# A change to a kernel

A Trainium2 kernel in raw Bass. Each change is traced through the code before it is run; then its result is given, and at the end why.

## The inputs

The reference program's inputs, by name, type and shape:

~~~text
x: float32 [6250, 256]
src: int32 [100000]
dst: int32 [100000]
edge_weight: float32 [100000]
L0_mix_Wqkv: float32 [768, 256]
L0_mix_bqkv: float32 [768]
L0_mix_Wproj: float32 [256, 256]
L0_mix_bproj: float32 [256]
L0_mix_temperature: float32 [1, 8, 1, 1]
L0_ffn_gate_w: float32 [256, 16]
L0_ffn_gate_b: float32 [16]
L0_ffn_w1: float32 [16, 256, 512]
L0_ffn_b1: float32 [16, 512]
L0_ffn_w2: float32 [16, 512, 256]
L0_ffn_b2: float32 [16, 256]
L0_ffn_gamma: float32 [256]
L0_ffn_beta: float32 [256]
~~~

## The kernel

This version passes the check below. Parts that the changes do not touch are left out, as marked.

~~~python
from contextlib import ExitStack
import concourse.bass as bass
from concourse import mybir
ALU = mybir.AluOpType
ACT = mybir.ActivationFunctionType
AX = mybir.AxisListType
F32 = mybir.dt.float32
I32 = mybir.dt.int32
BF16 = mybir.dt.bfloat16
U32 = mybir.dt.uint32
P = 128
N = 6250
E = 100000
C = 256
H, D = 8, 32
X = 16
F = 512
FC = F // P
NT = 50
NP = NT * P
EB = 8
GB = 12
NBK = 49
CT = 16
NCH = 49
ET = NCH * CT
assert ET * P >= E and NBK * P >= N
NB = 104
NRB = NB * EB // 64
assert NRB * 64 == NB * EB
DUMMY = 1024 * P
SPREAD = (N - P) // (P - 1)
assert SPREAD * (P - 1) + P - 1 < N
CW = CT * P + P
WID = NBK * CT
TG = 112
NTG = WID // TG
assert TG * NTG == WID and TG % CT == 0
BEND = [7, 14, 21, 28, 35, 42, 47, 49]
OHA = 6
CAP = (ET + 4) * P
LW = DUMMY + NBK * CAP
ROWS = 1 << 16
assert (DUMMY + NBK * CAP) // P < ROWS and NBK * ROWS + ROWS < 1 << 24 and DUMMY // P >= 2 * (NB * EB // 2) + 128
BIG = 16384
DW = 48
NK = NBK
QB = 4
NQB = (NK + QB - 1) // QB
SKIP = 3
KE = 4
KP = (NK - SKIP) * KE
EP = 416
assert EP % 2 == 0 and 2 * EP <= NB * EB and 2 * EP * P >= E + NBK * (P - 1)
TILES = -(-E // P)
OCTS, QUADS, PAIRED = (-(-(TILES - k * NBK) // (k + 1)) * (k + 1) // 2 for k in (7, 3, 1))
assert OCTS % 4 == 0 and (QUADS - OCTS) % 2 == 0
FINS = (4, 2, 2, 2)
QP = KP + sum(FINS)
PERS = (9, 9)
ENT = 4 * NBK
SCALE = float(D) ** 0.25
EPS_N = 1e-12
EPS_LN = 1e-5
U = 5
NU = NT // U
R = NP + P
ZW = C + 4
FT = 113
FTL = FT + 4
assert FT >= (2 * NK * P + X * (P - 1)) // P and FT % 4 == 1
ZR = X * R + 20 * P
def unit_tiles(u):
    return min(U, NK - u * U)
def width(b):
    return min(QB, NK - QB * b)
def batch_of(c):
    return sum(c >= end for end in BEND)
def first_edge(z):
    if z >= 2 * NQB:
        return EP
    if z >= 2 * (NQB - 1):
        left = EP - QP - sum(PERS) * (NQB - 1)
        return EP - left + (z % 2) * (left // 2)
    return QP + sum(PERS) * (z // 2) + PERS[0] * (z % 2)
GAPS = 7
def gap_edges(z):
    first, n = first_edge(z), first_edge(z + 1) - first_edge(z)
    cut = [first + -(-i * n // GAPS) for i in range(GAPS + 1)]
    return [range(cut[i], cut[i + 1]) for i in range(GAPS)]
def finish_edges(i):
    return range(KP + sum(FINS[:i]), KP + sum(FINS[:i + 1]))
def pair_order():
    order = [("edge", e) for e in range(QP)]
    for z in range(2 * NQB):
        for i, gap in enumerate(gap_edges(z)):
            if i < 2 and z and z % 2 == 0:
                order.append(("proj", QB * (z // 2 - 1) + 2 * i))
            order += [("edge", e) for e in gap]
    order.append(("proj", NK - 1))
    return {what: i for i, what in enumerate(order)}
ORDER = pair_order()
PAIRS = len(ORDER)
def unit_edges(e):
    n = 4 if e < OCTS else 2 if e < QUADS else 1
    first = e - (e - (0 if e < OCTS else OCTS)) % n
    return range(first, first + n)
def sums(what, i):
    if what == "proj":
        return min(2, NK - i)
    if i != unit_edges(i)[-1]:
        return 0
    return 1 if i < PAIRED else 2
ADDS = [0]
for each in ORDER:
    ADDS.append(ADDS[-1] + sums(*each))
def banks():
    side, need, held, last, unit = {}, {}, [0, 0], 1, None
    for p, (what, i) in enumerate(ORDER):
        if what == "edge" and i != unit_edges(i)[0]:
            side[what, i] = unit
        else:
            last = 1 - (last if unit is None else unit)
            side[what, i] = last
            need[what, i] = held[last]
        held[side[what, i]] = ADDS[p + 1]
        if what == "edge":
            unit = None if sums(what, i) else side[what, i]
    return side, need
SIDE, OPEN = banks()
def program(nc, x, srcT, dstT, wT, wqkvT, bqkv, wprojT, bproj, temp, gate_w, gate_b, w1, b1T, w2, b2,
            gamma, beta, out):
    with ExitStack() as ctx:
        def sb(name, shape, dt=F32):
            return ctx.enter_context(nc.sbuf_tensor(name, shape, dt))
        def sem(name):
            return ctx.enter_context(nc.semaphore(name))
        def sems(name, n):
            return [sem(f"{name}{i}") for i in range(n)]
        ds = bass.ds
        def window(t, offset, dims):
            a = t
            return bass.AP(tensor=a.tensor, offset=a.offset + offset, ap=[list(a.ap[0])] + dims)
        xn_dram = nc.dram_tensor("xn_dram", [NK * P, C], F32).ap()
        rec_dram = nc.dram_tensor("rec_dram", [2 * LW, 1], I32).ap()
        sort_dram = nc.dram_tensor("sort_dram", [NCH * 2 * CW, 1], I32).ap()
        z_dram = nc.dram_tensor("z_dram", [ZR, ZW], F32).ap()
        sum_dram = [nc.dram_tensor(f"sum_dram{k}", [NP + P, C], F32).ap() for k in range(2)]
        acc = sb("acc", [P, NT, C])
        ident = sb("ident", [P, P])
        upper = sb("upper", [P, P])
        ones = sb("ones", [P, P])
        eps = sb("eps", [P, 1])
        gw = sb("gw", [P, 2, X])
        gb_b = sb("gb_b", [P, X])
        b1c = sb("b1c", [P, X * FC])
        iota16 = sb("iota16", [P, X])
        base16 = sb("base16", [P, X])
        mv = sb("mv", [P, NT, 2])
        rstd = sb("rstd", [P, NT])
        nbias = sb("nbias", [P, NT])
        beta_b = sb("beta_b", [P, C])
        tokU = sb("tokU", [P, U])
        idcol = sb("idcol", [P, U])
        df = sb("df", [P, U])
        ew = sb("ew", [P, U])
        wlow = sb("wlow", [P, U])
        wsum = sb("wsum", [P, U])
        wmask = sb("wmask", [P, 1])
        wslot = [sb(f"wslot{k}", [P, 1]) for k in range(4)]
        idxy = [sb(f"idxy{k}", [P, 1], I32) for k in range(4)]
        crun = sb("crun", [P, X])
        st = sb("st", [P, U, 6])
        std5 = sb("std5", [P, U])
        big = sb("big", [P, 2 * X * 1024])
        used = [0]
        def part(shape, dt=F32):
            n = 1
            for k in shape[1:]:
                n *= k
            a = big[:, used[0]:used[0] + n]
            used[0] += n
            if dt != F32:
                a = a.bitcast(dt)
            if len(shape) == 3:
                a = a.rearrange("p (a b) -> p a b", a=shape[1])
            if len(shape) == 4:
                a = a.rearrange("p (a b c) -> p a b c", a=shape[1], b=shape[2])
            return a
        wproj = part([P, 2, C])
        bproj_b = big[:, used[0]:used[0] + C]
        nrmq = part([P, NK, H])
        bprojE = part([P, C])
        bvT = part([P, 2])
        vmask = part([P, 1])
        blk = part([P, P])
        sel = part([P, 4, P])
        temp_b = part([P, H])
        fac = part([P, H])
        ssc = part([P, 2 * H])
        unsorted = big[:, used[0]:used[0] + 15 * P]
        assert 15 * P <= 3 * NB * EB
        dstA = part([P, NB * EB], I32)
        locA = part([P, NB * EB])
        wA = part([P, NB * EB])
        iotaP = part([P, P])
        either = used[0]
        wqkv = part([P, 2, 3 * C])
        bqkv_b = part([P, 2 * C])
        scratch0 = used[0]
        qkvb = part([P, C])
        sq = part([P, 2 * C])
        ss = part([P, 2 * H])
        nrm = part([P, H])
        rn = part([P, H])
        kd = [part([P, H, DW]) for _ in range(2)]
        KX = 1 + 2 * P
        kx = [part([P, 2, KX]) for _ in range(2)]
        vb = [part([P, C]) for _ in range(2)]
        kk0 = part([P, H, 16, D])
        over = used[0]
        used[0] = either
        fin = [part([P, 512]) for _ in range(2)]
        ling = [part([P, 386]) for _ in range(2)]
        selT = part([P, 4, P])
        m2T = [part([P, 4, P]) for _ in range(2)]
        m16 = [part([P, P]) for _ in range(2)]
        linT = [part([P, P]) for _ in range(2)]
        gram = [part([P, P]) for _ in range(2)]
        gvec = [part([P, 1]) for _ in range(2)]
        cvec = [part([P, 1]) for _ in range(2)]
        qfree = used[0]
        used[0] = either
        dterm = part([P, 512])
        rden = part([P, 512])
        qT = [part([P, 512]) for _ in range(2)]
        assert used[0] <= either + 2308
        used[0] = qfree
        sqq = [part([P, 512]) for _ in range(2)]
# ... lines 240 to 371 left out
        FTH = -(-FTL // 2)
# ... lines 373 to 386 left out
        bank = [ctx.enter_context(nc.psum_tensor(f"bank{k}", [P, 512], F32)) for k in range(4)]
        bqk = ctx.enter_context(nc.psum_tensor("bqk", [P, 1024], F32))
        b67 = ctx.enter_context(nc.psum_tensor("b67", [P, 1024], F32))
# ... lines 390 to 505 left out
        ZST = [16 * len(range(k, NU, 3)) for k in range(3)]
        ZSC = [sum(32 * unit_tiles(u) for u in range(k, NU, 3)) for k in range(3)]
# ... lines 508 to 528 left out
        s_csc = sem("s_csc")
        s_fn = sem("s_fn")
        s_gm = sem("s_gm")
        s_fo = sem("s_fo")
        s_ost = sem("s_ost")
        s_here = sem("s_here")
        NCONST = 30
        NFIRST = 21
        NCLOAD = 16 * 9
        block = ctx.enter_context(nc.Block())
        def load_group(u):
            return u if u < 2 else 1 + u // 2
        def unit_rows(table, u, n):
            return table[u * U * P:(u + 1) * U * P, :].rearrange("(p r) c -> p r c", r=U)[:, 0:n, :]
        @block.sync
        def _(sp):
            def load_x(i, k):
                u = 2 * i + k
                sp.dma_start(acc[:, ds(u * U, U), :],
                             x[ds(u * U * P, U * P), :].rearrange("(u p) c -> p u c", p=P)).then_inc(s_xin[k], 16)
            sp.dma_start(srcI, srcT).then_inc(s_etab, 16)
            sp.dma_start(dstI, dstT).then_inc(s_edw, 16)
            sp.dma_start(wE, wT).then_inc(s_edw, 16)
            load_x(0, 0)
            load_x(0, 1)
            sp.wait_ge(s_zero, 1)
            sp.dma_start(rec_dram[LW:LW + DUMMY, :].rearrange("(p r) o -> p (r o)", p=P),
                         zero[:, 0:DUMMY // P].bitcast(I32)).then_inc(s_rz, 16)
            sp.dma_start(sort_dram.rearrange("(n r) o -> n (r o)", r=CW)[:, CT * P:CW], zero[0:2 * NCH, 0:P].bitcast(I32)
                         ).then_inc(s_rz, 16)
            sp.dma_start(beta_b[:], beta.partition_broadcast(P)).then_inc(s_gb, 16)
            sp.wait_ge(s_const, NCONST)
            sp.dma_start(rec_dram[0:DUMMY, :].rearrange("(p r) o -> p (r o)", p=P), spread).then_inc(s_rz, 16)
            def store_sorted(c):
                sp.wait_ge(s_foldS, c + 1)
                sp.dma_start(sort_dram[c * 2 * CW:(c + 1) * 2 * CW, :].rearrange("(w r) o -> w (r o)", w=2)[:, 0:CT * P]
                             .rearrange("w (c s) -> w c s", c=CT),
                             permC[c % 2][0:32, :].bitcast(I32)).then_inc(s_sort[c % 2], 16)
            def store_xn(u):
                sp.wait_ge(s_xn, u + 1)
                n = min(U, NK - u * U)
                sp.dma_start(xn_dram[u * U * P:(u * U + n) * P, :].rearrange("(u p) c -> p u c", p=P),
                             rows[:, u * U:u * U + n, :]).then_inc(s_xnst, 16)
            for c in range(NCH):
                if c + 1 < NU // 2:
                    for k in range(2):
                        sp.wait_ge(s_xin[k], 16 * (c + 1))
                        load_x(c + 1, k)
                store_sorted(c)
                if 2 <= c < NU + 2:
                    store_xn(c - 2)
                if NU + 2 <= c < 2 * NU + 2:
                    a = U * (c - NU - 2)
                    sp.dma_start(sum_dram[1][a * P:(a + U) * P, :].rearrange("(p r) c -> p (r c)", p=P), zero).then_inc(s_zz, 16)
                if c == 2 * NU + 2:
                    for k in range(2):
                        sp.dma_start(sum_dram[k][NP:NP + P, :], zero[:, 0:C]).then_inc(s_zz, 16)
                    sp.dma_start(z_dram[X * R:, :].rearrange("(r p) c -> p r c", p=P),
                                 pad0.unsqueeze(1).broadcast_to([P, 20, ZW])).then_inc(s_pz, 16)
            def load_w(m, e):
                if m == 1:
                    sp.dma_start(w1s[:, e], w1[e].rearrange("(c p) f -> p c f", p=P)).then_inc(s_w, 16)
                else:
                    sp.dma_start(w2s[:, e], w2[e].rearrange("(c p) f -> p c f", p=P)).then_inc(s_w, 16)
            for e in range(4, X):
                sp.wait_ge(s_qT, 2 * (e - 3) + 2)
                load_w(2, e)
            sp.wait_ge(s_add, ADDS[PAIRS])
            pieces = [(1, e) for e in range(X)] + [(2, e) for e in range(4)]
            per = -(-len(pieces) // NU)
            for u in range(NU):
                for m, e in pieces[per * u:per * (u + 1)]:
                    load_w(m, e)
                n = unit_tiles(u)
                sp.wait_ge(s_z, u * U + n)
                sp.dma_start(unit_rows(sum_dram[0], u, n), zt5[u % 3][:, 0:n, 0:C]).then_inc(s_zst[u % 3], 16)
            sp.wait_ge(s_dz, 4)
            sp.wait_ge(s_tab, 1)
            for e in range(X // 2):
                row = sp.value_load(tailI[0:1, e:e + 1], min_val=0, max_val=X * R - P)
                sp.dma_start(z_dram[ds(row, P), :], padrow).then_inc(s_tail, 16)
            for k in range(3):
                sp.wait_ge(s_zsc[k], ZSC[k])
            sp.wait_ge(s_tail, 16 * X)
            sp.wait_ge(s_pz, 16)
            sp.wait_ge(s_tab, 2)
            def load_z(t, k):
                row = sp.value_load(rowI[0:1, ds(t, 1)], min_val=0, max_val=ZR - P)
                sp.dma_start(zt[k], z_dram[ds(row, P), :]).then_inc(s_ztin[k], 16)
            def load_b2(t, k):
                ex = sp.value_load(expI[0:1, ds(t, 1)], min_val=0, max_val=X - 1)
                sp.dma_start(b2t[k], bass.AP(tensor=b2.tensor, offset=b2.offset + ex * C, ap=[[0, P], [1, C]])).then_inc(s_b2in[k], 16)
            for k in range(2):
                load_z(k, k)
            load_b2(0, 0)
            with sp.Fori(0, FT // 4) as i:
                for k in range(4):
                    t = 4 * i + k
                    sp.wait_ge(f_zT, t + 1)
                    sp.wait_ge(f_meta, t + 1)
                    load_z(t + 2, k % 2)
                    sp.wait_ge(f_yo, t + 2)
                    load_b2(t + 1, (k + 1) % 2)
            for k in range(2):
                sp.wait_ge(s_ztin[k], 16 * (FT // 2 + 1))
                sp.wait_ge(s_b2in[k], 16 * (FT // 2 + 1 - k))
            for k in range(4):
                sp.wait_ge(s_ysc[k], 16 * len(range(k, FT, 4)))
            sp.wait_ge(f_w, FT + 2)
            for k in range(3):
                sp.wait_ge(s_zst[k], ZST[k])
            for u in range(NU):
                n = unit_tiles(u)
                for k, a in ((0, zc[u]), (1, z1[u])):
                    sp.dma_start(a[:, 0:n, :], unit_rows(sum_dram[k], u, n)).then_inc(s_zl[load_group(u)], 16)
                if u == 0:
                    sp.dma_start(gamma_b, gamma.partition_broadcast(P)).then_inc(s_gb, 16)
            for u in range(NU):
                sp.wait_ge(s_fo, u + 1)
                n = unit_tiles(u)
                sp.dma_start(out[u * U * P:(u * U + n) * P, :].rearrange("(u p) c -> p u c", p=P), zc[u][:, 0:n, :]).then_inc(s_ost, 16)
            sp.wait_ge(s_ost, 16 * NU)
        @block.gpsimd
        def _(pool):
            n = [0]
            def done(ins):
                n[0] += 1
                ins.then_inc(s_const, 1)
            def masked(t, pattern, op, base, cm, fill, also=None):
                pool.wait_ge(s_const, n[0])
                done(pool.affine_select(out=t, in_=t, pattern=pattern, compare_op=op, fill=fill, base=base,
                                        channel_multiplier=cm))
            done(pool.memset(eps[:], EPS_LN))
            done(pool.iota(tokU[:], [[1, U]], base=0, channel_multiplier=U, allow_small_or_imprecise_dtypes=True))
            pool.memset(zero, 0.0).then_inc(s_zero, 1)
            done(pool.memset(ident[:], 0.0))
            done(pool.memset(upper[:], 1.0))
            done(pool.memset(ones[:], 1.0))
            done(pool.memset(blk, 1.0))
            done(pool.memset(vmask, 1.0))
            done(pool.iota(iota16[:], [[1, X]], base=0, channel_multiplier=0, allow_small_or_imprecise_dtypes=True))
            done(pool.iota(base16[:], [[R, X]], base=0, channel_multiplier=0, allow_small_or_imprecise_dtypes=True))
            done(pool.iota(iotaP, [[1, P]], base=0, channel_multiplier=0, allow_small_or_imprecise_dtypes=True))
            done(pool.iota(iotaBf, [[1, NBK], [0, CT]], base=0, channel_multiplier=0, allow_small_or_imprecise_dtypes=True))
            done(pool.iota(pidx, [[0, 1]], base=0, channel_multiplier=1, allow_small_or_imprecise_dtypes=True))
            done(pool.iota(pidxI, [[0, 1]], base=0, channel_multiplier=1))
            done(pool.iota(colj, [[64, NRB]], base=0, channel_multiplier=1, allow_small_or_imprecise_dtypes=True))
            done(pool.memset(hi64, 0.0))
            done(pool.memset(triF, 1.0))
            done(pool.iota(iotaC, [[1, CT]], base=BIG // P, channel_multiplier=0, allow_small_or_imprecise_dtypes=True))
            done(pool.iota(bselI, [[-(TG // CT), NTG], [1, NBK]], base=0, channel_multiplier=0, allow_small_or_imprecise_dtypes=True))
            masked(ident[:], [[-1, P]], ALU.not_equal, 0, 1, 1.0)
            masked(upper[:], [[1, P]], ALU.is_gt, 0, -1, 0.0)
            masked(triF, [[1, TG]], ALU.is_gt, 0, -1, 0.0)
            assert n[0] == NFIRST
            masked(hi64, [[0, 1]], ALU.is_ge, 63, -1, 1.0)
            masked(blk, [[-D, 4], [0, D]], ALU.is_ge, 0, 1, 0.0)
            masked(blk, [[D, 4], [0, D]], ALU.is_ge, D - 1, -1, 0.0)
            masked(vmask, [[0, 1]], ALU.is_ge, N - 1 - (NK - 1) * P, -1, 0.0)
            done(pool.iota(selR, [[1, 16], [1, D]], base=1, channel_multiplier=0, allow_small_or_imprecise_dtypes=True))
            done(pool.iota(selI, [[0, 16], [1, D]], base=0, channel_multiplier=0, allow_small_or_imprecise_dtypes=True))
            done(pool.iota(spread.rearrange("p (g r) -> p g r", r=P), [[0, DUMMY // (P * P)], [SPREAD * P, P]], base=0, channel_multiplier=P))
            done(pool.memset(pad0, 0.0))
            pool.wait_ge(s_const, n[0])
            done(pool.iota(pad0[:, C:C + 1], [[0, 1]], base=NP, channel_multiplier=1, allow_small_or_imprecise_dtypes=True))
            assert n[0] == NCONST
            pool.wait_ge(s_csumS, 3)
            pool.tensor_tensor(wshift[:, 0:2 * C], wshift[:, 0:2 * C], bqkv_b, ALU.add).then_inc(s_shift, 1)
            pool.wait_ge(s_shift, 1)
            for c in range(2):
                pool.tensor_tensor(wqkv[:, c, :], wqkv[:, c, :], wshift, ALU.add).then_inc(s_wqkv, 1)
                pool.wait_ge(s_wqkv, c + 1)
            pool.wait_ge(s_rz, 48)
            pool.wait_ge(s_B, 1)
            pool.iota(tailz[0:64, :].bitcast(I32), [[SPREAD * P, P]], base=0, channel_multiplier=P).then_inc(s_tailm, 1)
            pool.memset(tailz[64:P, :], 0.0).then_inc(s_tailm, 1)
            pool.wait_ge(s_tailm, 2)
            def fetch_batch(m):
                k, end = m % 2, BEND[m]
                first = BEND[m - 1] if m else 0
                pool.wait_ge(s_idxs, m + 1)
                for c in range(first, end):
                    pool.wait_ge(s_sort[c % 2], 16 * (c // 2 + 1))
                    if m >= 2:
                        pool.wait_ge(s_scat, 16 * BEND[m - 2])
                    pool.indirect_dma_start(out=win[7 * k + c - first].bitcast(I32), out_offset=None, in_=sort_dram,
                                            in_offset=bass.IndirectOffsetOnAxis(ap=idxg[k][:, c - first:c - first + 1], axis=0)
                                            ).then_inc(s_win[c - first], 16)
            def move(c):
                m = batch_of(c)
                j = c - (BEND[m - 1] if m else 0)
                pool.wait_ge(s_win[j], 16 * (m + 1))
                if c:
                    pool.wait_ge(s_scat, 16 * c)
                pool.indirect_dma_start(out=rec_dram, in_=win[7 * (m % 2) + j].bitcast(I32), in_offset=None,
                                        out_offset=bass.IndirectOffsetOnAxis(ap=idxs[m % 2][:, j:j + 1], axis=0)
                                        ).then_inc(s_scat, 16)
            last = len(BEND) - 1
            for m in range(last):
                fetch_batch(m)
                for c in range(BEND[m - 1] if m else 0, BEND[m] - (2 if m == last - 1 else 0)):
                    move(c)
            fetch_batch(last)
            for c in range(BEND[last - 1] - 2, NCH):
                move(c)
            pool.wait_ge(s_idxt, 1)
            pool.wait_ge(s_scat, 16 * NCH)
            pool.indirect_dma_start(out=rec_dram, in_=tailz.bitcast(I32), in_offset=None,
                                    out_offset=bass.IndirectOffsetOnAxis(ap=idxt[:, 0:1], axis=0)
                                    ).then_inc(s_scat, 16)
            pool.wait_ge(s_idxr, 1)
            pool.wait_ge(s_scat, 16 * (NCH + 1))
            rec_rows = rec_dram.rearrange("(l r) o -> l (r o)", r=P)
            for g in range(NRB):
                pool.indirect_dma_start(out=rg[g].bitcast(I32), out_offset=None, in_=rec_rows,
                                        in_offset=bass.IndirectOffsetOnAxis(ap=idxr[:, g:g + 1], axis=0)
                                        ).then_inc(s_rg[g // 2], 16)
            pool.wait_ge(s_xnst, 16 * NU)
            for t in range(2 * EP):
                if t % 64 == 0:
                    pool.wait_ge(s_recs, t // 64 + 1)
                if t >= GB and t % 2 == 0:
                    pool.wait_ge(s_pair, ORDER["edge", (t - GB) // 2] + 1)
                pool.indirect_dma_start(out=gx[t % GB], out_offset=None, in_=xn_dram,
                                        in_offset=bass.IndirectOffsetOnAxis(ap=dstA[:, t:t + 1], axis=0)
                                        ).then_inc(s_gath[t // 2 % (GB // 2)], 16)
            def scatter_z(u, k):
                pool.wait_ge(s_idxz, u + 1)
                pool.sem_inc(s_here, 1)
                for j in range(unit_tiles(u)):
                    for m in range(2):
                        pool.indirect_dma_start(out=z_dram, in_=zt5[k][:, j, :], in_offset=None,
                                                out_offset=bass.IndirectOffsetOnAxis(ap=idxz[k][:, j, m:m + 1], axis=0)
                                                ).then_inc(s_zsc[k], 16)
            pool.wait_ge(s_gst, 1)
            pool.memset(padrow, 0.0).then_inc(s_dz, 1)
            pool.iota(thr, [[P, NT]], base=0, channel_multiplier=0, allow_small_or_imprecise_dtypes=True).then_inc(s_dz, 1)
            pool.iota(tau, [[1, FTL]], base=0, channel_multiplier=0, allow_small_or_imprecise_dtypes=True).then_inc(s_dz, 1)
            pool.wait_ge(s_dz, 3)
            pool.iota(padrow[:, C:C + 1], [[0, 1]], base=NP, channel_multiplier=1, allow_small_or_imprecise_dtypes=True).then_inc(s_dz, 1)
            for u in range(NU):
                scatter_z(u, u % 3)
            pool.wait_ge(s_gb, 16)
            for k in range(3):
                pool.wait_ge(s_zst[k], ZST[k])
            for t in range(FT):
                pool.wait_ge(f_ys, t + 1)
                if t >= 2:
                    pool.wait_ge(s_ysc[(t - 2) % 4], 16 * ((t - 2) // 4 + 1))
                pool.indirect_dma_start(out=sum_dram[t % 2], in_=yo[t % 4], in_offset=None,
                                        out_offset=bass.IndirectOffsetOnAxis(ap=idxy[t % 4][:, 0:1], axis=0),
                                        compute_op=ALU.add).then_inc(s_ysc[t % 4], 16)
                if 4 <= t < 4 + NK:
                    mine = acc[:, t - 4, :]
                    pool.tensor_tensor(mine, mine, beta_b[:], ALU.add).then_inc(s_xb, 1)
            pool.wait_ge(s_gb, 32)
            for u in range(NU):
                pool.wait_ge(s_fn, u + 1)
                n = unit_tiles(u)
                pool.tensor_tensor(zc[u][:, 0:n, :], zc[u][:, 0:n, :], gamma_b.unsqueeze(1).broadcast_to([P, n, C]), ALU.mult).then_inc(s_gm, 1)
        @block.scalar
        def _(act):
            act.dma_start(wqkv, wqkvT.rearrange("(c p) n -> p c n", p=P)).then_inc(s_cload, 16)
            act.dma_start(wproj, wprojT.rearrange("(c p) n -> p c n", p=P)).then_inc(s_cload, 16)
            act.dma_start(bqkv_b, bqkv[0:2 * C].partition_broadcast(P)).then_inc(s_cload, 16)
            act.dma_start(bvT, bqkv[2 * C:3 * C].rearrange("(c p) -> p c", p=P), allow_slow_non_contiguous=True).then_inc(s_cload, 16)
            act.dma_start(bproj_b, bproj.partition_broadcast(P)).then_inc(s_cload, 16)
            act.dma_start(temp_b, temp.partition_broadcast(P)).then_inc(s_cload, 16)
            act.dma_start(gb_b[:], gate_b.partition_broadcast(P)).then_inc(s_cload, 16)
            act.dma_start(gw[:], gate_w.rearrange("(c p) n -> p c n", p=P)).then_inc(s_cload, 16)
            act.dma_start(b1c[:], b1T).then_inc(s_cload, 16)
            act.sem_inc(f_zTe, 2)
            act.sem_inc(f_hTe, 2)
            act.wait_ge(s_const, 1)
            def answer(q, out_, in_, func, **kw):
                act.wait_ge(s_ask, q + 1)
                act.activation(out_, in_, func, **kw).then_inc(s_act, 1)
            NORM_ASKS = 2 * NU
            def unit_root(u, q):
                answer(q, std5[:], mv[:, ds(u * U, U), 1:2].rearrange("p u o -> p (u o)"), ACT.Sqrt, bias=eps[:])
            def norm_rows(u):
                act.wait_ge(s_ask, 2 * u + 2)
                for j in range(min(U, NK - u * U)):
                    t = u * U + j
                    row = rows[:, ds(t, 1), :].rearrange("p o c -> p (o c)")
                    a = act.activation(row, acc[:, ds(t, 1), :].rearrange("p o c -> p (o c)"), ACT.Identity, scale=rstd[:, ds(t, 1)], bias=nbias[:, ds(t, 1)])
                a.then_inc(s_xn, 1)
            act.wait_ge(s_const, NCONST)
            def sort_totals(c):
                act.wait_ge(s_tt, c + 1)
                if c >= 2:
                    act.wait_ge(s_tot, c - 1)
                act.activation(ttS[c % 2][0:TG, 0:NTG], ps_tt, ACT.Copy).then_inc(s_ttS, 1)
            def sort_table(c):
                m = batch_of(c)
                act.wait_ge(s_tot, c + 1)
                if m >= 2:
                    act.wait_ge(s_idxs, m - 1)
                act.activation(ntab[m % 2][:, c - (BEND[m - 1] if m else 0), :], ps_tot, ACT.Copy).then_inc(s_totS, 1)
            def sort_perm(c):
                act.wait_ge(s_perm, c + 1)
                if c >= 2:
                    act.wait_ge(s_fold, c - 1)
                act.activation(perm4[c % 2], ps_perm, ACT.Copy).then_inc(s_perm4, 1)
            def sort_fold(c):
                act.wait_ge(s_fold, c + 1)
                if c >= 2:
                    act.wait_ge(s_sort[c % 2], 16 * (c // 2))
                act.activation(permC[c % 2][0:32, :], ps_fold, ACT.Copy).then_inc(s_foldS, 1)
            def sort_slots(c):
                act.wait_ge(s_pk, c + 1)
                if c >= 2:
                    act.wait_ge(s_perm, c - 1)
                for t in range(OHA):
                    act.activation(ohs[c % 2][:, t, :], iotaP, ACT.Square, scale=-1.0, bias=pkF[c % 2][:, 1, t:t + 1]
                                   ).then_inc(s_oha0, 1)
                act.wait_ge(s_oha0, OHA * (c + 1))
                mine = ohs[c % 2][:, 0:OHA, :]
                act.activation(mine, mine, ACT.Relu, scale=-1.0, bias=ones[:, 0:1]).then_inc(s_oha, 1)
            sort_totals(0)
            sort_table(0)
            for i, (lo, hi) in enumerate(((0, 512), (512, 3 * C))):
                act.wait_ge(s_csum, i + 1)
                act.activation(wshift[:, lo:hi], ps_csum[:, 0:hi - lo], ACT.Copy, scale=-1.0 / C).then_inc(s_csumS, 1)
            act.activation(bqkv_b, bqkv_b, ACT.Copy, scale=1.0 / C).then_inc(s_csumS, 1)
            for c in range(NCH):
                if c:
                    sort_perm(c - 1)
                if c < NCH - 1:
                    sort_totals(c + 1)
                sort_slots(c)
                if c < NCH - 1:
                    sort_table(c + 1)
                if c:
                    sort_fold(c - 1)
                if c < NU:
                    unit_root(c, 2 * c)
                if 0 < c <= NU:
                    norm_rows(c - 1)
            sort_perm(NCH - 1)
            sort_fold(NCH - 1)
            def offsets(q):
                if 4 * q < 2 * EP:
                    if 4 * q >= 2 * EB:
                        act.wait_ge(s_pair, ORDER["edge", 2 * q - EB + 1] + 1)
                    act.wait_ge(s_recs, NRB)
                    for t in range(4 * q, 4 * q + 4):
                        act.activation(wd[t % (2 * EB)], iotaP, ACT.Square, scale=-1.0, bias=locA[:, t:t + 1]).then_inc(s_off, 1)
            def evac_xT(s, k):
                act.wait_ge(s_xTp, s + 1)
                act.activation(xT[k], ps_xT.rearrange("p (c n) -> p c n", c=2), ACT.Identity, bias=ones[:, 0:1]).then_inc(s_xT, 1)
            def key_turn(s):
                k = s % 2
                if s >= SKIP:
                    offsets(2 * (s - SKIP) + 2)
                act.wait_ge(s_qkv, s + 1)
                if s == 0:
                    act.wait_ge(s_xnst, 16 * NU)
                if s:
                    act.wait_ge(s_ask, NORM_ASKS + s)
                act.activation(sq, bqk[:, 0:2 * C], ACT.Square).then_inc(s_sq, 1)
                if s:
                    act.wait_ge(s_kd, s)
                act.activation(qkvb, bqk[:, C:2 * C], ACT.Copy).then_inc(s_qk, 1)
                act.activation(rows[:, s, :], bqk[:, 0:C], ACT.Copy).then_inc(s_qk, 1)
                if s >= 2:
                    act.wait_ge(s_acc, s - 1)
                act.activation(vb[k], bqk[:, 2 * C:3 * C], ACT.Copy).then_inc(s_vb, 1)
                answer(NORM_ASKS + s, nrm, ss[:, H:2 * H], ACT.Sqrt, scale=SCALE ** -2)
                act.activation(nrmq[:, s, :], ss[:, 0:H], ACT.Sqrt, scale=SCALE ** -2).then_inc(s_nq, 1)
                if s < NK - 1:
                    evac_xT(s + 1, 1 - k)
                if s >= SKIP:
                    offsets(2 * (s - SKIP) + 3)
                act.wait_ge(s_kd, s + 1)
                kh = kd[k][:, :, 0:D].rearrange("p (a h) d -> p a h d", a=2)
                act.activation(kx[k][:, :, 1:1 + P].rearrange("p a (h d) -> p a h d", h=4), kh, ACT.Copy)
                act.activation(kx[k][:, :, 1 + P:KX].rearrange("p a (h d) -> p a h d", h=4), kh, ACT.Square).then_inc(s_kx, 1)
            act.wait_ge(s_pz, 16)
            act.wait_ge(s_cload, NCLOAD)
            evac_xT(0, 0)
            for s in range(NK):
                if s == SKIP:
                    offsets(0)
                    offsets(1)
                key_turn(s)
                if s == 1:
                    act.wait_ge(s_bktT, 1)
                    act.activation(tileB, ps_bkt, ACT.Copy).then_inc(s_bktld, 1)
            for i in range(4):
                for e in finish_edges(i):
                    if e % 2 == 0:
                        offsets(e // 2 + 2)
            def turn_q(z):
                n = P * width(z // 2)
                act.wait_ge(s_qT, z + 1)
                if z >= 2:
                    act.wait_ge(s_ym, 16 * (z - 1))
                    act.wait_ge(s_t, z - 1)
                act.activation(qT[z % 2][:, 0:n], ps_X[:, 0:n], ACT.Copy)
                act.activation(sqq[z % 2][:, 0:n], ps_X[:, 0:n], ACT.Square).then_inc(s_qTc, 1)
            def query_half(z):
                n = P * width(z // 2)
                mine = [e // 2 + 2 for e in range(first_edge(z), first_edge(z + 1)) if e % 2 == 0]
                def features(g):
                    for h in range(4):
                        m = 16 * z + 4 * g + h
                        act.wait_ge(s_sel, m + 1)
                        if m >= 8:
                            act.wait_ge(s_ym, m - 7)
                        act.activation(feat[g % 2][h][:, 0:n], bank[h][:, 0:n], ACT.Square).then_inc(s_feat, 1)
                def ahead(i):
                    for q in mine[i:i + 1]:
                        offsets(q)
# ... lines 943 to 958 left out
            def gate_root(u):
                act.wait_ge(s_gst, u + 1)
                n = unit_tiles(u)
                act.activation(std5[:, 0:n], mv[:, u * U:u * U + n, 1:2].rearrange("p u o -> p (u o)"), ACT.Sqrt, bias=eps[:]
                               ).then_inc(s_grt, 1)
# ... lines 964 to 973 left out
            def gate_exp(u):
                act.wait_ge(s_df, u + 1)
                n = unit_tiles(u)
                act.activation(ew[:, 0:n], df[:, 0:n], ACT.Exp).then_inc(s_ew, 1)
            def gate_turn(u):
                for j in range(unit_tiles(u)):
                    g = (U * (u % 2) + j) % 2
                    act.wait_ge(s_zTp, u * U + j + 1)
                    act.activation(zT[g], ps_zT[g].rearrange("p (c n) -> p c n", c=2), ACT.Copy).then_inc(s_zT, 1)
# ... lines 983 to 994 left out
            def evac_zT(t, k):
                act.wait_ge(f_zT, t + 1)
                act.activation(zT[k % 2], ps_zT[k % 2].rearrange("p (c n) -> p c n", c=2), ACT.Copy).then_inc(f_zTe, 1)
            def weigh(t, k):
                act.wait_ge(f_yo, t + 3)
                act.wait_ge(f_meta, t + 1)
                act.activation(yo[k], yo[k], ACT.Copy, scale=wslot[k][:]).then_inc(f_ys, 1)
            def expert(t, k, more=True):
                ex = act.value_load(expI[0:1, ds(t, 1)], min_val=0, max_val=X - 1)
                act.wait_ge(f_hT, t + 1)
                for c in range(FC):
                    a = act.activation(hT[k % 2][:, c, :], ps_hT[k % 2][:, c * P:(c + 1) * P], ACT.Relu,
                                       bias=b1c[:, ds(ex * FC + c, 1)])
                a.then_inc(f_hTe, 1)
                if more:
                    evac_zT(t + 2, k)
# ... lines 1011 to 1024 left out
            def combine_root(u):
                act.wait_ge(s_cst, u + 1)
                n = unit_tiles(u)
                act.activation(std5[:, 0:n], mv[:, u * U:u * U + n, 1:2].rearrange("p u o -> p (u o)"), ACT.Sqrt, bias=eps[:]
                               ).then_inc(s_crt, 1)
            def combine_rows(u):
                act.wait_ge(s_csc, u + 1)
                for j in range(unit_tiles(u)):
                    t = u * U + j
                    a = act.activation(zc[u][:, j, :], zc[u][:, j, :], ACT.Identity, scale=rstd[:, t:t + 1], bias=nbias[:, t:t + 1])
                a.then_inc(s_fn, 1)
# ... lines 1036 to 1039 left out
        def _(v):
            n = [0]
            base = [0]
            def mark(ins):
                n[0] += 1
                ins.then_inc(s_dve, 1)
                return base[0] + n[0]
            def need(k):
                v.wait_ge(s_dve, k)
            def join():
                v.wait_ge(s_dve, base[0] + n[0])
            def link(ins):
                mark(ins)
                join()
            def loop(first, last, body):
                start = base[0] + n[0]
                per = body_steps[body]
                with v.Fori(first, last) as i:
                    base[0], n[0] = start + (i - first) * per, 0
                    body(i, False)
                    assert n[0] == per, n[0]
                base[0], n[0] = start + (last - first) * per, 0
            def flat(a):
                return a.rearrange("p o c -> p (o c)")
            def tile(t):
                return flat(acc[:, ds(t, 1), :])
            v.sem_inc(f_yo, 2)
            def row_stats(row, u, n=U):
                for j in range(n):
                    mark(v.bn_stats(st[:, j, :], row(j)))
                join()
                v.sem_inc(s_here, 1)
                for j in range(n):
                    mark(v.bn_aggr(flat(mv[:, ds(u * U + j, 1), :]), st[:, j, :]))
                join()
            def row_scales(mean, r, b, q):
                v.wait_ge(s_act, q + 1)
                link(v.reciprocal(r, std5[:]))
                link(v.scalar_tensor_tensor(out=b, in0=mean, scalar=-1.0, in1=r, op0=ALU.mult, op1=ALU.mult))
            def unit_scales(u, q):
                cols = ds(u * U, U)
                row_scales(mv[:, cols, 0:1].rearrange("p u o -> p (u o)"), rstd[:, cols], nbias[:, cols], q)
                v.sem_inc(s_ask, 1)
            def norm_stats(u, i, k):
                v.wait_ge(s_xin[k], 16 * (i + 1))
                row_stats(lambda j: tile(u * U + j), u)
            def norm_step(u):
                if 0 < u <= NU:
                    unit_scales(u - 1, u - 1)
                if u < NU:
                    norm_stats(u, u // 2, u % 2)
                    v.sem_inc(s_ask, 1)
            def count(c):
                k = c % 2
                if c >= 2:
                    v.wait_ge(s_rank, c - 1)
                v.tensor_tensor(Bm[k], bktB[:, c * CT:(c + 1) * CT].unsqueeze(1).broadcast_to([P, NBK, CT]), iotaB,
                                ALU.is_equal).then_inc(s_B, 1)
            def places(m):
                k = m % 2
                first = BEND[m - 1] if m else 0
                w = BEND[m] - first
                v.wait_ge(s_totS, BEND[m])
                if m:
                    at = mark(v.tensor_copy(brun[:, 0, :], brun[:, BEND[m - 1] - (BEND[m - 2] if m > 1 else 0), :]))
                    need(at)
                N_ = ntab[k][:, 0:w, 0:NBK]
                S_ = ntab[k][:, 0:w, NBK:2 * NBK]
# ... lines 1108 to 1145 left out
                if m >= 2:
                    v.wait_ge(s_scat, 16 * BEND[m - 2])
                at = mark(v.scalar_tensor_tensor(out=idxg[k][:, 0:w], in0=offs[:, 0, 0:w], scalar=float(first * 2 * CW),
                                                 in1=gbase[:, 0:w], op0=ALU.add, op1=ALU.add))
# ... lines 1150 to 1152 left out
            def sort_chunk(c):
# ... lines 1154 to 1156 left out
                v.tensor_reduce(rawI, ps_rank[k].rearrange("p (b t) -> p t b", t=CT), AX.X, ALU.max).then_inc(s_pos, 1)
                if c + 2 < NCH:
                    count(c + 2)
                v.wait_ge(s_pos, c + 1)
# ... lines 1161 to 1178 left out
                m = batch_of(c)
                if c + 1 == BEND[m]:
                    places(m)
                join()
# ... lines 1183 to 1236 left out
            def sort_finish():
                last = brun[:, BEND[-1] - BEND[-2], :]
                mark(v.scalar_tensor_tensor(out=jsel, in0=iotaP[:, 0:NBK], scalar=colp, in1=last, op0=ALU.is_equal, op1=ALU.mult, accum_out=off))
                link(v.tensor_tensor(fsel, last, bbase, ALU.subtract))
                v.tensor_tensor(idxt[:], off, tailw, ALU.add).then_inc(s_idxt, 1)
                classes = [slice(NBK * i, NBK * (i + 1)) for i in range(4)]
# ... lines 1243 to 1259 left out
                mark(v.tensor_scalar(fbeg[:, ENT - 1:ENT], frow[:, ENT - 1:ENT], -float(NBK * ROWS), None, ALU.add))
                v.wait_ge(s_perm, NCH)
                join()
                for g in range(NRB):
# ... lines 1264 to 1284 left out
            def qrow(t):
                return flat(rows[:, ds(t, 1), :])
            def weights(q):
                if 4 * q < 2 * EP:
                    mine = wdA[:, 4 * q % (2 * EB):4 * q % (2 * EB) + 4, :]
                    v.wait_ge(s_off, 4 * (q + 1))
                    v.scalar_tensor_tensor(out=mine, in0=mine, scalar=0.0,
                                           in1=wA[:, 4 * q:4 * q + 4].unsqueeze(2).broadcast_to([P, 4, P]),
                                           op0=ALU.is_equal, op1=ALU.mult).then_inc(s_d, 1)
# ... lines 1294 to 1303 left out
            def add_bias(b):
                v.wait_ge(s_add, ADDS[ORDER["edge", first_edge(2 * b + 1) - 1] + 1])
                mine = acc[:, QB * b:QB * b + width(b), :]
                link(v.tensor_tensor(mine, mine, bprojE.unsqueeze(1).broadcast_to([P, width(b), C]), ALU.add))
            def collect_proj(i):
                p = ORDER["proj", i]
                v.wait_ge(s_pair, p + 1)
                for j in range(min(2, NK - i)):
                    v.wait_ge(s_add, ADDS[p] + j)
                    v.tensor_tensor(tile(i + j), tile(i + j), ps_pair[SIDE["proj", i]][:, C * j:C * (j + 1)], ALU.add).then_inc(s_add, 1)
            def edge(e):
                if e % 2 == 0:
                    weights(e // 2 + 2)
                collect_edge(e)
            def shifted(k, h):
                return v.tensor_tensor(kk[k][:, h], window(kd[k], h * DW, [[0, 16], [1, D]]),
                                       window(kd[k], h * DW + 1, [[1, 16], [1, D]]), ALU.mult)
# ... lines 1321 to 1358 left out
                def edges(i):
                    for e in finish_edges(i):
                        edge(e)
# ... lines 1362 to 1399 left out
            def scale_queries(b):
                w = width(b)
                by = nrmq[:, QB * b:QB * b + w, :]
                link(v.reciprocal(by, by))
                link(v.tensor_tensor(by, by, fac.unsqueeze(1).broadcast_to([P, w, H]), ALU.mult))
                mine = rows[:, QB * b:QB * b + w, :].rearrange("p t (h d) -> p (t h) d", d=D)
                v.tensor_tensor(mine, mine, by.rearrange("p t h -> p (t h)").unsqueeze(2).broadcast_to([P, w * H, D]), ALU.mult).then_inc(s_qr, 1)
# ... lines 1407 to 1410 left out
                def edges(i):
                    for e in gaps[i]:
                        edge(e)
                def next_proj(j):
                    if a == 0 and b and j < width(b - 1):
                        collect_proj(QB * (b - 1) + j)
# ... lines 1417 to 1444 left out
            def scales(u, root, done_):
                n = unit_tiles(u)
                cols = slice(u * U, u * U + n)
                v.wait_ge(root, u + 1)
                link(v.reciprocal(rstd[:, cols], std5[:, 0:n]))
                v.scalar_tensor_tensor(out=nbias[:, cols], in0=mv[:, cols, 0:1].rearrange("p u o -> p (u o)"), scalar=-1.0,
                                       in1=rstd[:, cols], op0=ALU.mult, op1=ALU.mult).then_inc(done_, 1)
            def gate_front(u):
                n = unit_tiles(u)
                row_stats(lambda j: tile(u * U + j), u, n)
                v.sem_inc(s_gst, 1)
# ... lines 1456 to 1502 left out
            def combine_front(u):
                n = unit_tiles(u)
                v.wait_ge(s_zl[load_group(u)], 32 if u < 2 else 64)
                link(v.tensor_tensor(zc[u][:, 0:n, :], zc[u][:, 0:n, :], z1[u][:, 0:n, :], ALU.add))
                row_stats(lambda j: zc[u][:, j, :], u, n)
                v.sem_inc(s_cst, 1)
            def combine_out(u):
                v.wait_ge(s_gm, u + 1)
                n = unit_tiles(u)
                v.tensor_tensor(zc[u][:, 0:n, :], zc[u][:, 0:n, :], acc[:, u * U:u * U + n, :], ALU.add).then_inc(s_fo, 1)
# ... lines 1513 to 1518 left out
            sort_setup()
            for c in range(NCH):
                sort_chunk(c)
                if c == 0:
# ... lines 1523 to 1578 left out
            def copy_w(t, k, first=False):
                ex = v.value_load(expI[0:1, ds(t, 1)], min_val=0, max_val=X - 1)
                if not first:
                    v.wait_ge(f_hT, t - 1)
                v.tensor_copy(w1c[k % 2], w1s[:, ds(ex, 1), :, :].rearrange("p o c f -> p (o c) f")).then_inc(f_w, 1)
# ... lines 1584 to 1593 left out
            def expert_four(i, first):
                for k in range(4):
                    t = 4 * i + k
                    meta(t + 1, k + 1, i)
                    v.wait_ge(f_y, t + 1)
                    v.wait_ge(s_b2in[k % 2], 32 * i + 16 * (k // 2 + 1))
                    v.tensor_tensor(yo[k], ps_y2[k % 2], b2t[k % 2], ALU.add).then_inc(f_yo, 1)
                    copy_w(t + 3, k + 1)
# ... lines 1602 to 1625 left out
        def _(pe):
            pe.wait_ge(s_const, NCONST)
            def totals(c):
                pe.wait_ge(s_B, c + 1)
                if c:
                    pe.wait_ge(s_ttS, c)
                bm = Bm[c % 2].rearrange("p b t -> p (b t)")
                for g in range(NTG):
                    a = pe.matmul(ps_tt[:, g:g + 1], bm[:, TG * g:TG * (g + 1)], onesB[:, 0:1], start=True, stop=True)
                a.then_inc(s_tt, 1)
# ... lines 1636 to 1666 left out
            def fold(c):
                pe.wait_ge(s_perm4, c + 1)
                if c:
                    pe.wait_ge(s_foldS, c)
                else:
                    pe.wait_ge(s_bpe, 1)
                pe.matmul(ps_fold, fold4, perm4[c % 2], start=True, stop=True).then_inc(s_fold, 1)
# ... lines 1674 to 1685 left out
            pe.wait_ge(s_csumS, 2)
            for c in range(NCH):
                if c < NCH - 1:
                    totals(c + 1)
                    rank(c + 1)
                if c:
                    fold(c - 1)
                permute(c)
            fold(NCH - 1)
            def turn_records():
                for g in range(NRB):
                    pe.wait_ge(s_rg[g // 2], 16 * min(2, NRB - g // 2 * 2))
                    if g >= 2:
                        pe.wait_ge(s_recs, g - 1)
                    pe.transpose(ps_rec[g % 2], rg[g], ident[:]).then_inc(s_rect, 1)
            def edge(e):
# ... lines 1702 to 1705 left out
                for j in range(2):
# ... lines 1707 to 1711 left out
                    if e < PAIRED:
                        a = pe.matmul(to[:, 0:C], wd[t % (2 * EB)], gx[t % GB], start=(e == unit[0] and j == 0),
                                      stop=(e == unit[-1] and j == 1), skip_group_check=True)
                    else:
                        a = pe.matmul(to[:, C * j:C * (j + 1)], wd[t % (2 * EB)], gx[t % GB], start=True, stop=True, skip_group_check=True)
                a.then_inc(s_pair, 1)
# ... lines 1718 to 1729 left out
            def moments(s, part_):
# ... lines 1731 to 1735 left out
                if part_ < 2:
                    for j in range(4):
                        h = 4 * part_ + j
                        pe.matmul(bank[part_][D * j:D * (j + 1), :], vb[k][:, D * h:D * (h + 1)],
                                  kk[k][:, h].rearrange("p s i -> p (s i)"), start=(s == 0), stop=(s == NK - 1),
                                  skip_group_check=True)
                else:
                    for c in range(2):
                        pe.matmul(bank[2 + c][:, 0:KX], vb[k][:, P * c:P * (c + 1)], kx[k][:, c, :], start=(s == 0), stop=False,
# ... lines 1745 to 1748 left out
            def turn_xn(s):
                if s:
                    pe.wait_ge(s_vb, s)
                for c in range(2):
                    a = pe.transpose(ps_xT[:, c * P:(c + 1) * P], rows[:, s, c * P:(c + 1) * P], ident[:])
                a.then_inc(s_xTp, 1)
            def project_in(s):
                pe.wait_ge(s_xT, s + 1)
                if s == 0:
                    pe.wait_ge(s_wqkv, 2)
                for lo, hi in ((0, 512), (512, 3 * C)):
                    for c in range(2):
                        a = pe.matmul(bqk[:, lo:hi], xT[s % 2][:, c, :], wqkv[:, c, lo:hi], start=(c == 0), stop=(c == 1))
                a.then_inc(s_qkv, 1)
            def key_turn(s):
                def edges(a, b):
                    if s >= SKIP:
                        for i in range(a, b):
                            edge(KE * (s - SKIP) + i)
# ... lines 1768 to 1781 left out
            pe.wait_ge(s_xn, NU)
            pe.wait_ge(s_pos, NCH)
            turn_xn(0)
            project_in(0)
            def turn_table():
                pe.wait_ge(s_bkt, 1)
                flat_ = bktM.rearrange("p g n -> p (g n)")
                for lo, hi in ((0, 512), (512, NB * EB)):
                    a = pe.matmul(ps_bkt[:, lo:hi], ones[0:64, 0:1], flat_[:, lo:hi], start=True, stop=True)
                a.then_inc(s_bktT, 1)
# ... lines 1792 to 1801 left out
            def finish_units(i):
                for e in finish_edges(i):
                    edge(e)
# ... lines 1805 to 1821 left out
            def turn_q(z):
                b, c = z // 2, z % 2
                if z:
                    pe.wait_ge(s_denr, z)
                pe.wait_ge(s_qr, b + 1)
                for j in range(width(b)):
                    a = pe.transpose(ps_X[:, P * j:P * (j + 1)], rows[:, QB * b + j, P * c:P * (c + 1)], ident[:])
                a.then_inc(s_qT, 1)
            def select(z, g):
                n = P * width(z // 2)
                if z or g:
                    pe.wait_ge(s_feat, 16 * z + 4 * g)
                for h in range(4):
                    pe.matmul(bank[h][:, 0:n], sel[D * h:D * (h + 1), g, :], qT[z % 2][D * h:D * (h + 1), 0:n],
                              start=True, stop=True).then_inc(s_sel, 1)
            def answer(z, g):
                b, c = z // 2, z % 2
                n = P * width(b)
                if g == 0 and z:
                    pe.wait_ge(s_o, z)
                pe.wait_ge(s_feat, 16 * z + 4 * g + 4)
                for h in range(4):
                    pe.matmul(ps_Y[D * h:D * (h + 1), 0:n], m2T[c][:, g, D * h:D * (h + 1)], feat[g % 2][h][:, 0:n],
                                  start=(g == 0), stop=(g == 3), skip_group_check=True).then_inc(s_ym, 1)
            def answer_rest(z):
                b, c = z // 2, z % 2
                n = P * width(b)
                pe.matmul(ps_Y[:, 0:n], m16[c], sqq[c][:, 0:n], start=False, stop=False, skip_group_check=True)
                pe.matmul(ps_Y[:, 0:n], linT[c], qT[c][:, 0:n], start=False, stop=False, skip_group_check=True)
# ... lines 1851 to 1854 left out
                def edges(i):
                    for e in gaps[i]:
                        edge(e)
                def next_proj(j):
                    if c == 0 and b and j < width(b - 1):
                        proj(QB * (b - 1) + j)
# ... lines 1861 to 1892 left out
                def turn(j):
                    g = (U * k + j) % 2
                    pe.wait_ge(s_z, u * U + j + 1)
                    for c in range(2):
                        a = pe.transpose(ps_zT[g][:, c * P:(c + 1) * P], zt5[u % 3][:, j, c * P:(c + 1) * P], ident[:])
                    a.then_inc(s_zTp, 1)
# ... lines 1899 to 1927 left out
            def turn_z(t, k):
                for c in range(2):
                    a = pe.transpose(ps_zT[k % 2][:, P * c:P * (c + 1)], zt[k % 2][:, P * c:P * (c + 1)], ident[:])
                a.then_inc(f_zT, 1)
            def hidden(t, k):
                pe.wait_ge(f_zTe, t + 3)
                pe.wait_ge(f_w, t + 1)
                pe.wait_ge(f_hTe, t + 1)
                for f in range(FC):
                    for c in range(2):
                        a = pe.matmul(ps_hT[k % 2][:, f * P:(f + 1) * P], w1c[k % 2][:, c, f * P:(f + 1) * P],
                                      zT[k % 2][:, c, :], start=(c == 0), stop=(c == 1))
                a.then_inc(f_hT, 1)
# ... lines 1941 to 1966 left out
def kernel(x, src, dst, edge_weight, L0_mix_Wqkv, L0_mix_bqkv, L0_mix_Wproj, L0_mix_bproj, L0_mix_temperature,
# ... lines 1968 to 1971 left out
    def edges(a, fill=0):
        a = np.asarray(a)
        full = np.full((ET * P,), fill, a.dtype)
        full[:E] = a
        return np.ascontiguousarray(full.reshape(-1, P).T)
# ... lines 1977 to 1989 left out
    args = [nc.dram_tensor(k, a.shape, mybir.dt.from_np(a.dtype), kind="ExternalInput").ap() for k, a in arrays.items()]
    args.append(nc.dram_tensor("y_out", (NK * P, C), F32, kind="ExternalOutput").ap())
# ... lines 1992 to 1995 left out
~~~

## The check

Each version is built for the chip and then run in the instruction-level simulator with its race detector on. The run must end, and the outputs must be finite and agree with the reference within bounds. A version can fail by a data race, a semaphore race, a deadlock, NaN or inf, wrong values, a read of memory that it has not written, or a refusal by the build. The simulator fills memory that was never written with NaN and refuses most reads of bytes that still belong to an earlier tile. The race detector takes semaphore waits and drains, with what follows from them, as order. Queue order serves between TensorE's matmuls and transposes, except in the row-tile case below; on another engine it does not order a compute instruction's write after an earlier compute instruction's read, whatever the distance. It also counts as data races, when nothing orders them, two engines on one PSUM bank and 32-partition quadrant, reads included; two matmuls from different row tiles of one tiling mode into one bank and quadrant; and two Pool instructions in which different Q7 cores both read or both write the same 16 partitions, the cores being counted from each operand's start partition. A wait on an engine's compute instruction covers its earlier compute instructions. Most reads of SBUF or PSUM bytes last written under another tensor's name are refused, padding included.

## Change 1, to the kernel above

~~~diff
--- before.py
+++ after.py
@@ -36,7 +36,7 @@
 TG = 112
 NTG = WID // TG
 assert TG * NTG == WID and TG % CT == 0
-BEND = [7, 14, 21, 28, 35, 42, 47, 49]
+BEND = [7, 14, 21, 28, 35, 42, 46, 48, 49]
 OHA = 6
 CAP = (ET + 4) * P
 LW = DUMMY + NBK * CAP
~~~

### Trace

1. The diff has one hunk. `BEND` goes from eight ends (…42, 47, 49) to nine (…42, 46, 48, 49). It touches `batch_of`, `places`, `sort_table`, `fetch_batch`, `move`, `sort_finish`, the buffers `win`, `idxg`, `idxs`, `ntab` and `brun`, and the waits on `s_idxs`, `s_scat`, `s_win` and `s_totS`. No size in the printed lines depends on it.

2. Batch widths are now 7,7,7,7,7,7,4,2,1. None exceeds 7, so `win[7 * k + c - first]` stays inside its half. Batch 6 uses `win[0..3]`, batch 7 uses `win[7..8]`, batch 8 uses `win[0]`. In `sort_finish`, `last = brun[:, BEND[-1] - BEND[-2], :]` picks row 1, the end of a one-chunk batch. The body of `places` is partly left out, but its printed index for m = 8 is `BEND[7] - BEND[6]` = 2, matching batch 7's width.

3. Does the vector side stall for ever? `places(8)` runs at chunk 48 and waits `s_scat >= 16 * BEND[6]` = 736, i.e. chunks 0 to 45. Pool's m = 6 loop is range(42, 46), since last is 8 and last-1 is 7, so those 46 moves are issued before `fetch_batch(7)`. Move 45 needs sorted chunk 45, folded in the loops at c = 46, before chunk 48 completes. `places(7)` asks for 672, which chunks 0 to 41 supply. No cycle appears.

4. Scalar: `sort_table(48)` has m = 8 and waits `s_idxs >= 7`, given by `places(6)` at chunk 45. It writes `ntab[0]` column 0. `places(7)` waits `s_totS >= 48`, `places(8)` waits 49. These counts close.

5. Pool, first trip: m = 0 gathers chunks 0 to 6 on `s_win[0..6]`, then each move waits for 16 on its own semaphore. At m = 1 the next gathers raise the same semaphores to 32, but every move of batch 0 has already waited for its 16. At m = 6 chunks 42 to 45 raise `s_win[0..3]` to 112, and moves 42 to 45 wait for 112.

6. Pool, last trips: `fetch_batch(7)` gathers chunk 46 into `win[7]` with `s_win[0]` += 16, and chunk 47 into `win[8]` with `s_win[1]` += 16. The move range is `range(46, 48 - 2)`, which is empty. `fetch_batch(8)` follows: it waits `s_idxs >= 9`, `s_sort[0] >= 400` and `s_scat >= 736`, then gathers chunk 48 into `win[0]` with `s_win[0]` += 16. Only now does `move(46)` wait `s_win[0] >= 16 * 8` = 128.

7. Can two gathers feed that wait? `s_win[0]` was 112 after `move(42)`. Chunk 46's gather brings 16 and chunk 48's gather brings 16. None of the waits between them mentions `s_win[0]` or `s_win[1]`. `s_scat >= 736` covers scatters up to chunk 45, issued before chunk 46's gather. `s_idxs` and `s_sort` come from the sorting chain, which does not consume `win[7]` in any printed line. So both gathers may be in flight together.

8. Does the shared Pool queue order them? "DMA: Bandwidth & Descriptors" in the Trainium skill says that a semaphore counts independent engine completions, that two DMAs in flight on one semaphore can fill each other's count, and that one queue does not order completions. Thus 128 can be met by a mixture of increments from chunks 46 and 48 while part of `win[7]` is missing. The scatter of `move(46)` would then read a window not wholly landed.

9. For comparison, the old ends put chunks 45 and 46 at j = 3, 4 of batch 6, while the last fetch raised only `s_win[0]` and `s_win[1]` for chunks 47 and 48. The held-back moves and the early fetch used different semaphores. The new widths put held-back chunk 46 at j = 0, the slot chunk 48 also takes.

10. Remaining places: `move(47)` waits `s_win[1] >= 128`, raised by batches 0 to 7 only, so it is exact. `move(48)` waits `s_win[0] >= 144`, the full total. `win[0]` was last read by scatter 42, covered by 736. `idxs[0]` and `idxg[0]` are reused behind the same 736; the `idxs` write in the left-out lines is not visible.

11. The only fault found is at `move(46)`: its wait on `s_win[0]` can be met by different unordered increments. The read of `win[7]` is a data race consequent upon that, but the ambiguous wait is met first. The forecast is a semaphore race, with a data race as the lesser possibility.

Verdict before the run: it fails with a semaphore race (chance of passing: 5 in 100).

### Result

The version failed with a semaphore race.

~~~text
SemaphoreRace: Pool (I-1209) waits for semaphore $124 s_win0 >= 128, which can be met by Pool (I-1196) (incremented it to 128) and also by Pool (I-1207) (incremented it to 144): on hardware the wait may pass after either.
~~~

## Trying a fix

Steps 6 and 7 found this: I-1196 is chunk 46's gather, raising `s_win[0]` to 128; I-1207 is chunk 48's, raising it to 144. `move(46)` must wait for 128 before `fetch_batch(8)`. Holding back one move, not two, supplies that order; `move(47)` alone stays late, on `s_win[1]`.

~~~diff
--- before.py
+++ after.py
@@ -727,8 +727,8 @@
             for m in range(last):
                 fetch_batch(m)
-                for c in range(BEND[m - 1] if m else 0, BEND[m] - (2 if m == last - 1 else 0)):
+                for c in range(BEND[m - 1] if m else 0, BEND[m] - (1 if m == last - 1 else 0)):
                     move(c)
             fetch_batch(last)
-            for c in range(BEND[last - 1] - 2, NCH):
+            for c in range(BEND[last - 1] - 1, NCH):
                 move(c)
             pool.wait_ge(s_idxt, 1)
~~~

`move(46)` now waits for 128 before chunk 48's gather is issued, so the increment to 144 follows the wait. All 49 moves still run once. `places(8)` and `fetch_batch(8)` need `s_scat` at 736, which moves 0 to 45 supply; `move(46)` adds to it only after waiting for 736 itself. No cycle appears. The remaining risk is a left-out line of `places` that dislikes a batch of width one. Chance of passing: 88 in 100.

The patched version passed the check.

The run confirms that with `move(46)` ahead of `fetch_batch(8)` the wait for 128 is unambiguous, and that the left-out lines of `places` bear a width of one; the patched version was not run on a chip. It cures the fault and keeps the nine ends, but gives up fetching chunk 48 ahead of `move(46)`. "must wait for 128 before `fetch_batch(8)`" is too strong: a semaphore of its own for chunk 48's gather and move would also separate the counts.

## Why change 1 failed

The deciding rule comes from the Trainium skill's DMA page: two DMAs in flight on one semaphore can fill each other's count. For two DMAs on one semaphore, as here, an increment that a `>=` wait does not count is safe only when ordered after the wait or after the increments it counted.

Before the change, slots 3 and 4 of the held-back moves were not raised by the last fetch.

On a chip the fault could do harm: `move(46)` could read `win[7]` before chunk 46 has wholly landed, and its scatter could store stale records in `rec_dram` (not run).

The trace in hindsight. The forecast was right. Step 6 decided it by showing the empty range and the placement of `move(46)` after chunk 48's gather. Step 7 then found no wait between the gathers that requires the first to have landed, and step 9 named the slots that had kept the old ends safe. The result settles the question in step 7. Steps 2 and 10 touch left-out lines and say so; the finding does not rest on them, and the patched version passed with those lines as they are. The possible early read of `win[7]` is the same fault, and the patched version does not have it.

To carry over. When batch widths change in a pipeline that holds back some moves past the next fetch, list the slot of each held-back item and check that any raise of those slots' semaphores by the next fetch is ordered after the held-back wait, or after the increments that this wait counts.
